# A change to a kernel

A Trainium2 kernel in raw Bass. Each change is traced through the code before it is run; then its result is given, and at the end why.

## The inputs

From the reference program:

~~~python
kernel_name = 'mk_lm_tower_d2_tok_ids1024_r4_f1807c'
~~~

The reference program's inputs, by name, type and shape:

~~~text
x: int32 [2, 1024]
L0_tok_emb: float32 [8000, 256]
L0_tok_Wq: float32 [256, 256]
L0_tok_bq: float32 [256]
L0_tok_Wk: float32 [256, 256]
L0_tok_bk: float32 [256]
L0_tok_Wv: float32 [256, 256]
L0_tok_bv: float32 [256]
L0_tok_Wo: float32 [256, 256]
L0_tok_bo: float32 [256]
L0_attn_Wq: float32 [256, 256]
L0_attn_bq: float32 [256]
L0_attn_Wk: float32 [256, 256]
L0_attn_bk: float32 [256]
L0_attn_Wv: float32 [256, 256]
L0_attn_bv: float32 [256]
L0_attn_Wo: float32 [256, 256]
L0_attn_bo: float32 [256]
L0_attn_Wqs: float32 [3, 16]
L0_attn_bqs: float32 [3]
L0_attn_Wks: float32 [3, 16]
L0_attn_bks: float32 [3]
L0_attn_Wvs: float32 [3, 16]
L0_attn_bvs: float32 [3]
L0_attn_temp: float32 []
L0_ffn_clip_x: float32 [1]
L0_ffn_clip_down: float32 [1]
L0_ffn_w_gate: float32 [704, 256]
L0_ffn_w_up: float32 [704, 256]
L0_ffn_w_down: float32 [256, 704]
L1_attn_norm_weight: float32 [256]
L1_attn_router_w: float32 [8, 256]
L1_attn_router_b: float32 [8]
L1_attn_w_hg: float32 [8, 512, 256]
L1_attn_w_out: float32 [8, 256, 256]
L1_ffn_Wqkv: float32 [6, 256, 3072]
L1_ffn_q_scale: float32 [6, 64]
L1_ffn_k_scale: float32 [6, 64]
L1_ffn_Wo: float32 [6, 1024, 256]
L1_ffn_ln_g: float32 [6, 256]
L1_ffn_ln_b: float32 [6, 256]
L1_ffn_W1: float32 [6, 256, 1364]
L1_ffn_b1: float32 [6, 1364]
L1_ffn_W2: float32 [6, 682, 256]
L1_ffn_b2: float32 [6, 256]
~~~

## The kernel

This version passes the check below. Parts that the changes do not touch are left out, as marked.

~~~python
from contextlib import ExitStack
import numpy as np
import concourse.bass as bass
from concourse import mybir
P = 128
D = 256
BATCH = 2
SEQ = 1024
TOK = BATCH * SEQ
TILES = TOK // P
QT = SEQ // P
DC = D // P
CH = 512
CHUNKS = TOK // CH
HEADS = 16
HD = D // HEADS
VOCAB = 8000
ITERS = BATCH * HEADS
# ... lines 19 to 29 left out
        self.nc, self.ctx, self.ins, self.out = nc, ctx, ins, out
        self.n = 0
    def sem(self, name):
        self.n += 1
        return self.nc.alloc_semaphore(name=f"{name}_{self.n}")
    def sb(self, ctx, name, shape, dt=F32):
        self.n += 1
        return ctx.enter_context(self.nc.sbuf_tensor(f"{name}_{self.n}", shape, dt))
def wait(eng, sem, value):
    if isinstance(value, int) and value <= 0:
        return
    eng.wait_ge(sem, value)
# ... lines 42 to 45 left out
PAIR = 2
# ... lines 47 to 49 left out
        for dst, part in ((qs, blk // 2), (ks, 2 + blk % 2)):
# ... lines 51 to 73 left out
        units = [(ch, which, m) for ch in range(CHUNKS) for which in range(2) for m in range(DC)]
# ... lines 75 to 189 left out
                def split(n):
                    dve.wait_ge(qk_whole, n + 1)
                    dve.wait_ge(qk_high, n + 1)
                    dve.tensor_tensor(low[:, n % OUT_RING, :], whole[:, n % 2, :], high[:, n % OUT_RING, :].bitcast(F32), ALU.subtract).then_inc(qk_low, 1)
# ... lines 194 to 242 left out
def spin_projections(c, V, qs, ks, scratch, loaded, context, w, s, shared, after):
    nc, ins = c.nc, c.ins
    spins = 5
    with ExitStack() as ctx:
# ... lines 247 to 249 left out
        moments = c.sb(ctx, "moments", [P, TILES, 2])
        shifted = c.sb(ctx, "shifted", [P, TILES])
        power = c.sb(ctx, "power", [P, TILES])
        rstd = c.sb(ctx, "rstd", [P, TILES])
# ... lines 254 to 263 left out
        c_turned, c_taken, projected, added = c.sem("c_turned"), c.sem("c_taken"), c.sem("projected"), c.sem("added")
        counted, moments_ready, shift_done, rstd_ready, normed = c.sem("counted"), c.sem("moments_ready"), c.sem("shift_done"), c.sem("rstd_ready"), c.sem("normed")
        x_turned, x_taken = c.sem("x_turned"), c.sem("x_taken")
# ... lines 267 to 270 left out
        spin_done, spin_out, multiplied, crossed = c.sem("spin_done"), c.sem("spin_out"), c.sem("multiplied"), c.sem("crossed")
        spin_high = c.sem("spin_high")
        units = [(ch, which, m) for ch in range(CHUNKS) for which in range(2) for m in range(DC)]
# ... lines 274 to 280 left out
        with nc.Block() as block:
# ... lines 282 to 330 left out
            def _(pe):
                def turn(kind, g):
# ... lines 333 to 338 left out
                    for i in range(PAIR):
                        t = PAIR * g + i
                        for k in range(DC):
                            src = c.X[:, t, k * P:(k + 1) * P] if kind == "x" else context[:, t % QT, t // QT * D + k * P:t // QT * D + (k + 1) * P]
# ... lines 343 to 426 left out
            def _(act):
# ... lines 428 to 441 left out
                def take_query_key(n):
                    ch, which, m = units[n]
                    bias = bqs[:, m:m + 1] if which == 0 else s["bqk"][:, 1, m:m + 1]
# ... lines 445 to 450 left out
                def take_spin(ch, i):
                    act.wait_ge(spin_done, spins * ch + i + 1)
                    wait(act, spin_split, 2 * ch if i else 2 * ch - 1)
                    act.activation(five[:, i, :], c.PS[0:96, 6 + (spins * ch + i) % 2, :], ACT.Identity,
                                   bias=fold_bias[:, i:i + 1], scale=s["factor"][0:96, 0:1] if i == 0 else 1.0).then_inc(spin_out, 1)
# ... lines 456 to 486 left out
            def _(dve):
                def add_output(g):
                    dve.wait_ge(projected, g + 1)
                    dve.tensor_tensor(c.H[:, PAIR * g:PAIR * g + PAIR, :], c.PS[:, 2, :].rearrange("p (t d) -> p t d", t=PAIR),
                                      w["bo"][:, :].rearrange("p (o d) -> p o d", o=1).to_broadcast([P, PAIR, D]), ALU.add).then_inc(added, 1)
                def count(ch):
                    for t in range(4 * ch, 4 * ch + 4):
                        dve.wait_ge(added, t // PAIR + 1)
                        dve.bn_stats(stats[:, t, :], c.H[:, t, :]).then_inc(counted, 1)
                    for t in range(4 * ch, 4 * ch + 4):
                        dve.wait_ge(counted, t + 1)
                        dve.bn_aggr(moments[:, t, :], stats[:, t, :]).then_inc(moments_ready, 1)
                def norm(ch):
                    dve.wait_ge(rstd_ready, ch + 1)
                    for t in range(4 * ch, 4 * ch + 4):
                        dve.tensor_scalar(c.X[:, t, :], c.H[:, t, :], moments[:, t, 0:1], rstd[:, t:t + 1],
                                          ALU.subtract, ALU.mult).then_inc(normed, 1)
                def split(n):
                    dve.wait_ge(qk_whole, n + 1)
                    dve.wait_ge(qk_high, n + 1)
                    dve.tensor_tensor(low[:, n % SPIN_RING, :], whole[:, n % 2, :], high[:, n % SPIN_RING, :].bitcast(F32), ALU.subtract).then_inc(qk_low, 1)
# ... lines 508 to 572 left out
def attentions(c, shared):
    nc = c.nc
    with ExitStack() as outer:
# ... lines 576 to 589 left out
        after = {n: c.sem(n) for n in ("qk_high", "qk_low", "spin_split", "spin_stored")}
        after["stored"] = [c.sem(f"qk_stored{u}") for u in range(SPIN_RING)]
        first = nc.dram_tensor("tok_qk", (4, ITERS, HD, SEQ), F32, kind="Internal").ap()
# ... lines 593 to 618 left out
    ctx = ExitStack()
# ... lines 620 to 640 left out
        at = [k for k, _ in MISC_JOBS].index(kind)
# ... lines 642 to 906 left out
def chained(eng, sem):
    count = [0]
# ... lines 909 to 914 left out
IC = (INNER0 + P - 1) // P
QMAX = 127.0
MAGIC = 1.5 * 2.0 ** 23
EXPERTS = 8
# ... lines 919 to 927 left out
        at = 2 * DC * INNER0 // 2
# ... lines 929 to 981 left out
def join_outputs(c, context, wo, m):
    nc = c.nc
    gate_banks = [(w, j0, k) for w in range(2) for k in range(DC) for j0 in range(0, IC, 4)]
    with ExitStack() as ctx:
        CT = c.sb(ctx, "CT", [P, 2, DC, PAIR * P])
        stats = c.sb(ctx, "stats", [P, TILES, 6])
        moments = c.sb(ctx, "moments", [P, TILES, 2])
        shifted = c.sb(ctx, "shifted", [P, TILES])
        power = c.sb(ctx, "power", [P, TILES])
        rstd = c.sb(ctx, "rstd", [P, TILES])
# ... lines 992 to 996 left out
        diag = c.sb(ctx, "diag", [P, DC, P])
        power_set, diag_ready, w_rounded = c.sem("power_set"), c.sem("diag_ready"), c.sem("w_rounded")
        c_turned, c_taken, projected, added = c.sem("c_turned"), c.sem("c_taken"), c.sem("projected"), c.sem("added")
        counted, moments_ready, shift_done, rstd_ready, normed = c.sem("counted"), c.sem("moments_ready"), c.sem("shift_done"), c.sem("rstd_ready"), c.sem("normed")
        w_turned, w_taken, spread = c.sem("w_turned"), c.sem("w_taken"), c.sem("spread")
        part_done, peak_ready, all_peak, scaled = c.sem("part_done"), c.sem("peak_ready"), c.sem("all_peak"), c.sem("scaled")
        with nc.Block() as block:
# ... lines 1004 to 1070 left out
            def _(act):
# ... lines 1072 to 1092 left out
                for w in range(2):
                    act.activation(wq[:, w, :, :], m.wide[:, w, :, :], ACT.Copy, bias=-MAGIC).then_inc(w_rounded, 1)
                    take_context(2 + w)
                act.activation(dq[:, :, :], m.down[:, :, :], ACT.Copy, bias=-MAGIC).then_inc(w_rounded, 1)
# ... lines 1097 to 1107 left out
                act.activation(m.out_scale[:, :], c.PS[:, 6, 0:D], ACT.Copy)
            @block.vector
            def _(dve):
                def add_output(g):
                    dve.wait_ge(projected, g + 1)
                    at = slice(PAIR * g, PAIR * g + PAIR)
                    dve.tensor_tensor(c.H[:, at, :], c.PS[:, 2 + g % 2, :].rearrange("p (t d) -> p t d", t=PAIR), c.H[:, at, :], ALU.add).then_inc(added, 1)
                def count(ch):
                    for t in range(4 * ch, 4 * ch + 4):
                        dve.wait_ge(added, t // PAIR + 1)
                        dve.bn_stats(stats[:, t, :], c.H[:, t, :]).then_inc(counted, 1)
                    for t in range(4 * ch, 4 * ch + 4):
                        dve.wait_ge(counted, t + 1)
                        dve.bn_aggr(moments[:, t, :], stats[:, t, :]).then_inc(moments_ready, 1)
                def norm(ch):
                    dve.wait_ge(rstd_ready, ch + 1)
                    for t in range(4 * ch, 4 * ch + 4):
                        dve.tensor_scalar(c.X[:, t, :], c.H[:, t, :], moments[:, t, 0:1], rstd[:, t:t + 1],
                                          ALU.subtract, ALU.mult).then_inc(normed, 1)
                    dve.wait_ge(normed, 4 * ch + 4)
                    dve.tensor_reduce(parts[:, ch:ch + 1], c.X[:, 4 * ch:4 * ch + 4, :].rearrange("p t d -> p (t d)"), AX.X, ALU.max,
                                      apply_absolute_value=True).then_inc(part_done, 1)
                for k in range(DC):
                    dve.tensor_scalar(diag[:, k, :], c.ident[:, :], m.dsc[:, 0, k:k + 1], None, ALU.mult).then_inc(diag_ready, 1)
                for ch in range(CHUNKS):
                    add_output(2 * ch)
                    add_output(2 * ch + 1)
                    count(ch)
                    if ch:
                        norm(ch - 1)
                norm(CHUNKS - 1)
                dve.wait_ge(part_done, CHUNKS)
                dve.tensor_reduce(peak[:, 0:1], parts[:, :], AX.X, ALU.max).then_inc(peak_ready, 1)
# ... lines 1141 to 1144 left out
class Mixture:
    def __init__(self, c, ctx):
        self.RT = c.sb(ctx, "RT", [P, DC, TOK])
        self.mixed = c.sb(ctx, "mixed_hg", [P, BATCH, DC, 2 * D])
        self.mixed_out = c.sb(ctx, "mixed_out", [P, BATCH, DC, D])
# ... lines 1150 to 1157 stand in the diff
    with ExitStack() as ctx:
        xq = c.sb(ctx, "xq", [P, 2, 4 * D], BF16)
        xqT = c.sb(ctx, "xqT", [P, 2, DC, CH], BF16)
        hT = c.sb(ctx, "hT", [P, IC, TOK])
        table = c.sb(ctx, "table", [P, 1])
# ... lines 1163 to 1165 left out
        R = c.sb(ctx, "R", [P, 2, PAIR, D])
        gu_scale = c.sb(ctx, "gu_scale", [P, 2, IC])
        both = c.sb(ctx, "both_scales", [P, D])
        h_parts = c.sb(ctx, "h_parts", [P, CHUNKS, 2])
        peak = c.sb(ctx, "peak", [P, 2])
# ... lines 1171 to 1176 stand in the diff
        ones = c.sb(ctx, "ones", [P, P])
        nw = c.sb(ctx, "norm_w", [P, DC])
        rw = c.sb(ctx, "router_w", [P, 2, DC, E])
        rb = c.sb(ctx, "router_b", [P, E])
        mean = c.sb(ctx, "mean", [P, BATCH, DC])
        spread = c.sb(ctx, "mean_spread", [P, DC, P])
        lg = c.sb(ctx, "lg", [P, BATCH, 3, E])
        one = c.sb(ctx, "one", [P, BATCH, 3])
# ... lines 1185 to 1190 stand in the diff
        h_joined, r_ready, r_turned, r_taken, summed = (c.sem(n) for n in "h_joined r_ready r_turned r_taken summed".split())
        mean_ready, logits_done, routed, logits_ready, exped = (c.sem(n) for n in "mean_ready logits_done routed logits_ready exped".split())
        units = [(ch, j) for ch in range(CHUNKS) for j in range(IC)]
        PAIRS = TILES // PAIR
        with nc.Block() as block:
            @block.sync
            def _(sp):
                with nc.allow_non_contiguous_dma(reason="norm column, router columns"):
                    sp.dma_start(nw[:, :], ins["L1_attn_norm_weight"].rearrange("(k p) -> p k", p=P)).then_inc(r_loaded, 16)
                    sp.dma_start(rw[:, 0, :, :], ins["L1_attn_router_w_T"].rearrange("(k p) e -> p k e", p=P)).then_inc(r_loaded, 16)
                    sp.dma_start(rb[:, :], ins["L1_attn_router_b"].rearrange("(o e) -> o e", o=1).to_broadcast([P, E])).then_inc(r_loaded, 16)
                for e in range(E):
                    sp.dma_start(x.whg[:, e, :, :], ins["L1_attn_w_hg_T"][e].rearrange("(k p) n -> p k n", p=P)).then_inc(x.hg_loaded[e], 16)
                for e in range(E):
                    sp.dma_start(x.wout[:, e, :, :], ins["L1_attn_w_out_T"][e].rearrange("(k p) n -> p k n", p=P)).then_inc(x.out_loaded[e], 16)
            @block.gpsimd
            def _(pool):
# ... lines 1208 to 1210 left out
                pool.memset(hT[64:P, IC - 1, :], 0.0).then_inc(cleared, 1)
                pool.wait_ge(cleared, 3)
                pool.wait_ge(peak_ready, 1)
                pool.partition_all_reduce(peak[:, 1:2], peak[:, 0:1], P, bass.bass_isa.ReduceOp.max).then_inc(all_peak, 1)
                def deviations(g):
                    at = slice(PAIR * g, PAIR * g + PAIR)
                    pool.wait_ge(moments_ready, PAIR * g + PAIR)
                    pool.tensor_scalar(small[:, 0, at], moments[:, at, 1], EPS, None, ALU.add).then_inc(pool_step, 1)
# ... lines 1219 to 1224 stand in the diff
                    pool.wait_ge(pool_step, 4 * g + 3)
                    pool.tensor_scalar(small[:, 3, at], small[:, 2, at], RMS_EPS, None, ALU.add).then_inc(pool_step, 1)
                    pool.wait_ge(pool_step, 4 * g + 4)
                    pool.tensor_tensor(rr[:, at], small[:, 3, at], power[:, at], ALU.pow).then_inc(rr_ready, 1)
                def join(g):
                    at = slice(PAIR * g, PAIR * g + PAIR)
                    pool.wait_ge(normed, PAIR * g + PAIR)
                    pool.tensor_tensor(c.H[:, at, :], c.H[:, at, :], c.X[:, at, :], ALU.add).then_inc(h_joined, 1)
                for g in range(PAIRS + 1):
                    if g < PAIRS:
# ... lines 1235 to 1238 left out
            def _(pe):
                def turn(ch):
                    pe.wait_ge(x_rounded, ch + 1)
                    wait(pe, x_taken, ch)
# ... lines 1243 to 1247 left out
                def gate_up(n):
                    ch, j = units[n]
                    rows = rows_of(j, INNER0)
                    pe.wait_ge(x_taken, ch + 1)
# ... lines 1252 to 1266 left out
                def turn_normed(g):
                    pe.wait_ge(r_ready, PAIR * g + PAIR)
                    wait(pe, r_taken, g - 1)
                    for i in range(PAIR):
                        for k in range(DC):
                            mm = pe.transpose(c.PS[:, 2 + g % 2, (PAIR * k + i) * P:(PAIR * k + i + 1) * P], R[:, g % 2, i, k * P:(k + 1) * P], c.ident[:, :])
                    mm.then_inc(r_turned, 1)
                    if g % (PAIRS // BATCH) == 0:
                        wait(pe, mean_ready, DC * (g // (PAIRS // BATCH)))
# ... lines 1276 to 1279 left out
                    mm.then_inc(summed, 1)
                def logits(b):
# ... lines 1282 to 1284 left out
                    for k in range(DC):
                        mm = pe.matmul(c.PS[:, 7, 0:E], spread[:, k, :], rw[:, 1, k, :], start=(k == 0), stop=(k == DC - 1))
# ... lines 1287 to 1289 left out
                for ch in range(CHUNKS):
                    for j in range(IC):
                        gate_up(IC * ch + j)
                        if j == 1 and ch + 1 < CHUNKS:
                            turn(ch + 1)
                for g in range(PAIRS + 3):
                    if g < PAIRS:
                        down(g)
                    if g >= 3:
# ... lines 1299 to 1305 stand in the diff
                    act.wait_ge(x_magic, ch + 1)
                    wait(act, x_turned, ch - 1)
                    act.activation(xq[:, ch % 2, :], c.X[:, 4 * ch:4 * ch + 4, :].rearrange("p t d -> p (t d)"), ACT.Copy, bias=-MAGIC).then_inc(x_rounded, 1)
                def take_x(ch):
                    act.wait_ge(x_turned, ch + 1)
                    wait(act, gate_done, IC * (ch - 1))
                    act.activation(xqT[:, ch % 2, :, :], c.PS[:, 6, :].bitcast(BF16).rearrange("p (k t) -> p k t", k=DC), ACT.Copy).then_inc(x_taken, 1)
                def gated(n):
                    ch, j = units[n]
# ... lines 1315 to 1317 left out
                    act.activation(silu[0:rows, n % 2, :], c.PS[0:rows, 2 * (n % 3), :], ACT.Silu, scale=gu_scale[0:rows, 0, j:j + 1]).then_inc(silu_done, 1)
                def to_integers(g):
                    view = hT[:, :, PAIR * g * P:PAIR * (g + 1) * P]
                    act.activation(view, view, ACT.Copy, scale=m.act_scale[:, 1, 1:2], bias=MAGIC).then_inc(h_magic, 1)
                def round_h(g):
# ... lines 1323 to 1328 stand in the diff
                    wait(act, summed, g - 1)
                    for i in range(PAIR):
                        t = PAIR * g + i
                        act.activation(R[:, g % 2, i, :], c.X[:, t, :], ACT.Copy, scale=rr[:, t:t + 1]).then_inc(r_ready, 1)
                def exponentials(b):
                    act.wait_ge(logits_ready, b + 1)
                    act.activation(lg[:, b, 2, :], lg[:, b, 1, :], ACT.Exp).then_inc(exped, 1)
                act.activation(table[:, :], c.ident[:, 0:1], ACT.Silu)
# ... lines 1337 to 1339 left out
                for ch in range(CHUNKS):
                    for j in range(IC):
                        if j == 1 and ch + 1 < CHUNKS:
                            round_x(ch + 1)
# ... lines 1344 to 1349 stand in the diff
                round_h(0)
                for g in range(PAIRS + 2):
                    if g + 1 < PAIRS:
# ... lines 1353 to 1362 stand in the diff
                    at = c.X[:, 4 * ch:4 * ch + 4, :].rearrange("p t d -> p (t d)")
                    dve.tensor_scalar(at, at, m.act_scale[:, 0, 1:2], QMAX, ALU.mult, ALU.min).then_inc(x_clipped, 1)
                    dve.wait_ge(x_clipped, ch + 1)
                    dve.tensor_scalar(at, at, -QMAX - 1.0, MAGIC, ALU.max, ALU.add).then_inc(x_magic, 1)
                def multiply(n):
                    ch, j = units[n]
                    rows = rows_of(j, INNER0)
                    dve.wait_ge(silu_done, n + 1)
                    dve.scalar_tensor_tensor(out=hT[0:rows, j, ch * CH:(ch + 1) * CH], in0=c.PS[0:rows, 2 * (n % 3) + 1, :],
                                             scalar=gu_scale[0:rows, 1, j:j + 1], in1=silu[0:rows, n % 2, :],
                                             op0=ALU.mult, op1=ALU.mult).then_inc(h_done, 1)
                def largest(ch, part):
                    j0 = IC // 2 * part
                    dve.wait_ge(h_done, IC * ch + j0 + IC // 2)
                    dve.tensor_reduce(h_parts[:, ch, part:part + 1], hT[:, j0:j0 + IC // 2, ch * CH:(ch + 1) * CH], AX.XY, ALU.max,
                                      apply_absolute_value=True).then_inc(h_part, 1)
                def clip_h(g):
                    view = hT[:, :, PAIR * g * P:PAIR * (g + 1) * P]
                    dve.wait_ge(h_magic, g + 1)
                    dve.tensor_scalar(view, view, MAGIC + QMAX, MAGIC - QMAX - 1.0, ALU.min, ALU.max).then_inc(h_clipped, 1)
                def scale_output(g):
                    dve.wait_ge(down_done, g + 1)
                    dve.tensor_tensor(scaled_out[:, g % 2, :, :], c.PS[:, g % 2, :].rearrange("p (t d) -> p t d", t=PAIR),
                                      both[:, :].rearrange("p (o d) -> p o d", o=1).to_broadcast([P, PAIR, D]), ALU.mult).then_inc(out_scaled, 1)
                def add_output(g):
                    at = slice(PAIR * g, PAIR * g + PAIR)
                    dve.wait_ge(out_scaled, g + 1)
                    dve.tensor_tensor(c.H[:, at, :], c.H[:, at, :], scaled_out[:, g % 2, :, :], ALU.add).then_inc(ffn_added, 1)
                def count(g):
                    dve.wait_ge(ffn_added, g + 1)
                    for t in range(PAIR * g, PAIR * g + PAIR):
                        dve.bn_stats(stats[:, t, :], c.H[:, t, :]).then_inc(counted, 1)
# ... lines 1395 to 1405 stand in the diff
                        ins_ = dve.tensor_scalar(x.RT[:, k, PAIR * g * P:PAIR * (g + 1) * P], c.PS[:, 2 + g % 2, PAIR * k * P:PAIR * (k + 1) * P],
                                                 nw[:, k:k + 1], None, ALU.mult)
                    ins_.then_inc(r_taken, 1)
                def mean_of(b):
                    dve.wait_ge(summed, (b + 1) * (PAIRS // BATCH))
                    for k in range(DC):
                        dve.tensor_scalar(mean[:, b, k:k + 1], c.PS[:, 4 + k, 0:1], 1.0 / SEQ, None, ALU.mult).then_inc(route[b], 1)
                    dve.wait_ge(route[b], 2)
                    wait(dve, logits_done, b)
                    for k in range(DC):
                        dve.tensor_scalar(spread[:, k, :], ones[:, :], mean[:, b, k:k + 1], None, ALU.mult).then_inc(mean_ready, 1)
                def logits(b):
                    dve.wait_ge(logits_done, b + 1)
                    dve.tensor_tensor(lg[:, b, 0, :], c.PS[:, 7, 0:E], rb[:, :], ALU.add).then_inc(routed, 1)
                    dve.wait_ge(routed, b + 1)
                    dve.tensor_reduce(one[:, b, 0:1], lg[:, b, 0, :], AX.X, ALU.max).then_inc(route[b], 1)
                    dve.wait_ge(route[b], 3)
                    dve.tensor_scalar(lg[:, b, 1, :], lg[:, b, 0, :], one[:, b, 0:1], None, ALU.subtract).then_inc(logits_ready, 1)
                def shares(b):
                    dve.wait_ge(exped, b + 1)
                    dve.tensor_reduce(one[:, b, 1:2], lg[:, b, 2, :], AX.X, ALU.add).then_inc(route[b], 1)
                    dve.wait_ge(route[b], 4)
                    dve.reciprocal(one[:, b, 2:3], one[:, b, 1:2]).then_inc(route[b], 1)
                    dve.wait_ge(route[b], 5)
                    dve.tensor_scalar(x.share[:, b, :], lg[:, b, 2, :], one[:, b, 2:3], None, ALU.mult).then_inc(route[b], 1)
                route = [c.sem("route0"), c.sem("route1")]
                clip_x(0)
                dve.tensor_scalar(gu_scale[:, :, :], m.up_scale[:, :, :], m.act_scale[:, 0, 0:1], None, ALU.mult).then_inc(gu_ready, 1)
                for ch in range(1, CHUNKS):
                    clip_x(ch)
                dve.wait_ge(r_loaded, 48)
                for k in range(DC):
# ... lines 1438 to 1440 left out
                for ch in range(CHUNKS):
# ... lines 1442 to 1446 left out
                dve.wait_ge(h_part, 2 * CHUNKS)
# ... lines 1448 to 1455 left out
                for g in range(PAIRS + 4):
                    if g + 1 < PAIRS:
                        clip_h(g + 1)
                    if g < PAIRS:
# ... lines 1460 to 1476 stand in the diff
    E = EXPERTS
    with ExitStack() as ctx:
        hT = c.sb(ctx, "hT", [P, DC, TOK])
        keep = c.sb(ctx, "keep", [P, 2, SEQ])
# ... lines 1481 to 1487 stand in the diff
        power = c.sb(ctx, "power", [P, TILES])
# ... lines 1489 to 1502 stand in the diff
            @block.sync
            def _(sp):
                for ch in range(CHUNKS):
                    sp.wait_ge(added, 2 * ch + 2)
                    sp.dma_start(spilled[:, 4 * ch:4 * ch + 4, :], c.H[:, 4 * ch:4 * ch + 4, :]).then_inc(spill_done, 16)
                sp.wait_ge(spill_done, 16 * CHUNKS)
# ... lines 1509 to 1545 stand in the diff
                                at = b * SEQ + half * CH
                                mm = pe.matmul(c.PS[:, 4 * (n % 2) + 2 * w + half, :], x.mixed[:, b, k, w * D + o * P:w * D + (o + 1) * P],
                                               x.RT[:, k, at:at + CH], start=(k == 0), stop=(k == DC - 1))
                    mm.then_inc(hg_done, 1)
                def output(g):
# ... lines 1551 to 1587 stand in the diff
                    wait(act, scanned, n - 1)
                    act.activation(sig[:, n % 2, :], bank(n, 0), ACT.Sigmoid).then_inc(hg_sig, 1)
# ... lines 1590 to 1655 stand in the diff
LIN = LH * LD
WINDOW = 64
INNER1 = 682
W2C = (INNER1 + P - 1) // P
PAIRS = LH // 2
# ... lines 1661 to 1663 left out
GATE_AT = 64
def local_layers(c, spilled):
    nc, ins = c.nc, c.ins
    with ExitStack() as ctx:
        Y = c.X
        H = c.sb(ctx, "H_back", [P, TILES, D])
        V = c.sb(ctx, "V", [P, 2, LIN])
        Vw = c.sb(ctx, "V_window", [P, 3, LIN])
        kT = c.sb(ctx, "kT", [P, PAIRS, WINDOW + 4 * P])
        qT = c.sb(ctx, "qT", [P, 2, PAIRS * P])
# ... lines 1674 to 1677 left out
        oT = c.sb(ctx, "oT", [P, 2, PAIRS * P])
# ... lines 1679 to 1708 left out
        rstd = c.sb(ctx, "rstd", [P, 1])
# ... lines 1710 to 1716 left out
        S = {n: c.sem(n) for n in names}
        def some(name, count=2):
# ... lines 1719 to 1722 left out
        ss_ready, cos_done, swp_done, summed, rotated = some("ss_ready"), some("cos_done"), some("swp_done"), some("summed"), some("rotated")
# ... lines 1724 to 1784 left out
        with nc.Block() as block:
            @block.sync
            def _(sp):
# ... lines 1788 to 1878 left out
                first = (0, 0, 0)
# ... lines 1880 to 1979 left out
                    pool.tensor_tensor(rstd[:, :], vare[:, :], power[:, 0:1], ALU.pow).then_inc(S["rstd_ready"], 1)
# ... lines 1981 to 2016 left out
            def _(pe):
                def transpose_x(tile):
                    n, j, ly = tile
                    area_free(pe, T_JOBS, "x", 0, n, T_BANKS)
                    bank = turned("x", 0, j)
# ... lines 2022 to 2038 left out
                def transpose_q(tile, half):
                    n, j, ly = tile
                    area_free(pe, T_JOBS, "qt", half, n, T_BANKS)
                    bank = turned("qt", half, j)
# ... lines 2043 to 2047 left out
                def transpose_k(tile, half):
                    n, j, ly = tile
                    area_free(pe, T_JOBS, "kt", half, n, T_BANKS)
                    bank = turned("kt", half, j)
# ... lines 2052 to 2056 left out
                def scores(tile, u):
                    n, j, ly = tile
                    first = j % QT == 0
# ... lines 2060 to 2075 left out
                def transpose_p(tile, q):
                    n, j, ly = tile
                    area_free(pe, T_JOBS, "p", q, n, T_BANKS)
                    bank = turned("p", q, j)
# ... lines 2080 to 2083 left out
                def weigh(tile, u):
                    n, j, ly = tile
                    area_free(pe, T_JOBS, "o", u, n, T_BANKS)
                    bank = turned("o", u, j)
# ... lines 2088 to 2111 left out
                def transpose_xn(tile):
                    n, j, ly = tile
                    area_free(pe, T_JOBS, "xn", 0, n, T_BANKS)
                    bank = turned("xn", 0, j)
# ... lines 2116 to 2119 left out
                def ffn_in(tile, part):
# ... lines 2121 to 2126 left out
                    bank = wide("f", part, j)
# ... lines 2128 to 2201 left out
            def _(act):
# ... lines 2203 to 2216 left out
                def take_qk(tile, w, half):
# ... lines 2218 to 2223 left out
                    src = wide("qk"[w], half, j)
# ... lines 2225 to 2239 left out
                def take_k(tile, half):
# ... lines 2241 to 2243 left out
                    src = turned("kt", half, j).rearrange("p (i t) -> p i t", i=4)
# ... lines 2245 to 2263 left out
                def exponentials(tile, q):
                    n, j, ly = tile
                    act.wait_ge(neg_done[q], n + 1)
                    wait(act, sums_ready[q], n)
                    for i in range(4):
                        h = 4 * q + i
                        src = probs[:, h, :]
                        ins_ = act.activation(probs[:, h, :], src, ACT.Exp, bias=neg[:, h:h + 1], accum_out=psum_[:, h:h + 1])
                    ins_.then_inc(exp_done[q], 1)
                def gelu(tile, part):
# ... lines 2274 to 2277 left out
                    bank = wide("f", (0, 2)[part], j)
# ... lines 2279 to 2281 left out
                    else:
                        act.activation(hg[:, 4, :], bank[:, 0:P], ACT.Gelu, bias=b1[:, W2C + 4:W2C + 5])
                        ins_ = act.activation(hg[0:TAIL1, 5, :], bank[GATE_AT:GATE_AT + TAIL1, 2 * P:3 * P], ACT.Gelu,
                                              bias=b1[GATE_AT:GATE_AT + TAIL1, W2C + 5:W2C + 6])
# ... lines 2286 to 2330 left out
            def _(dve):
# ... lines 2332 to 2377 left out
                def maxima(tile, q):
# ... lines 2379 to 2381 left out
                    src = probs[:, 4 * q:4 * q + 4, :]
# ... lines 2383 to 2401 left out
                def moments(tile, part):
# ... lines 2403 to 2410 left out
                def moments_ready(tile):
# ... lines 2412 to 2428 left out
                def gate(tile, part):
# ... lines 2430 to 2434 left out
                    bank = wide("f", part + 1, j)
# ... lines 2436 to 2522 left out
        c.PS = ctx.enter_context(nc.psum_tensor("PS", [P, 8, CH], F32))
        c.ident = c.sb(ctx, "ident", [P, P])
        c.identb = c.sb(ctx, "identb", [P, P], BF16)
        c.X = c.sb(ctx, "X", [P, TILES, D])
        spilled = nc.dram_tensor("spilled", (P, TILES, D), F32, kind="Internal").ap()
        with ExitStack() as first:
            c.H = c.sb(first, "H", [P, TILES, D])
# ... lines 2530 to 2538 left out
def rotary_tables():
    half = np.arange(0, LD, 2, dtype=np.float32)
# ... lines 2541 to 2546 left out
    scale = base[None, :].astype(np.float64) ** power[:, None].astype(np.float64)
    scale = np.concatenate([scale, scale], -1)
# ... lines 2549 to 2551 left out
def layouts(inputs):
# ... lines 2553 to 2584 left out
    for w in range(2):
        for f in range(W2C):
            part = a["L1_ffn_b1"][:, w * INNER1 + f * P:w * INNER1 + min((f + 1) * P, INNER1)]
# ... lines 2588 to 2590 left out
    norm = [a[f"L1_ffn_ln_{name}"].reshape(LAYERS, DC, P).transpose(0, 2, 1) for name in "gb"]
# ... lines 2592 to 2609 left out
~~~

## The check

Each version is built for the chip and then run in the instruction-level simulator with its race detector on. The run must end, and the outputs must be finite and agree with the reference within bounds. A version can fail by a data race, a semaphore race, a deadlock, NaN or inf, wrong values, a read of memory that it has not written, or a refusal by the build. The simulator fills memory that was never written with NaN and refuses most reads of bytes that still belong to an earlier tile.

## Change 1, to the kernel above

~~~diff
--- before.py
+++ after.py
@@ -1150,8 +1150,39 @@
         self.whg = c.sb(ctx, "whg", [P, EXPERTS, DC, 2 * D])
         self.wout = c.sb(ctx, "wout", [P, EXPERTS, DC, D])
         self.share = c.sb(ctx, "share", [P, BATCH, EXPERTS])
+        self.diag = c.sb(ctx, "share_diag", [P, EXPERTS, P])
+        self.mixed_in, self.diag_ready = c.sem("mixed_in"), c.sem("diag_ready")
+        self.blended, self.blend_taken = c.sem("blended"), c.sem("blend_taken")
         self.hg_loaded = [c.sem(f"hg_loaded{e}") for e in range(EXPERTS)]
         self.out_loaded = [c.sem(f"out_loaded{e}") for e in range(EXPERTS)]
+    def mix(self, dve, n, first=0, last=EXPERTS):
+        b, o = n // DC, n % DC
+        dst = self.mixed[:, b, :, :].rearrange("p k (w i) -> p k w i", w=2)[:, :, :, o * P:(o + 1) * P]
+        for e in range(first, last):
+            if n == 0:
+                dve.wait_ge(self.hg_loaded[e], 16)
+            src = self.whg[:, e, :, :].rearrange("p k (w i) -> p k w i", w=2)[:, :, :, o * P:(o + 1) * P]
+            if e == 0:
+                dve.tensor_scalar(dst, src, self.share[:, b, 0:1], None, ALU.mult).then_inc(self.mixed_in, 1)
+            else:
+                dve.wait_ge(self.mixed_in, EXPERTS * n + e)
+                dve.scalar_tensor_tensor(out=dst, in0=src, scalar=self.share[:, b, e:e + 1], in1=dst, op0=ALU.mult, op1=ALU.add).then_inc(self.mixed_in, 1)
+    def set_diagonals(self, dve, c, b):
+        wait(dve, self.blended, b)
+        dve.tensor_tensor(self.diag[:, :, :], c.ident[:, :].rearrange("p (o f) -> p o f", o=1).to_broadcast([P, EXPERTS, P]),
+                          self.share[:, b, :].rearrange("p (e o) -> p e o", o=1).to_broadcast([P, EXPERTS, P]), ALU.mult).then_inc(self.diag_ready, 1)
+    def blend(self, pe, c, b, bank, part):
+        pe.wait_ge(self.diag_ready, b + 1)
+        k, half = part // 2, part % 2
+        for e in range(EXPERTS // 2 * half, EXPERTS // 2 * (half + 1)):
+            if b == 0 and k == 0:
+                pe.wait_ge(self.out_loaded[e], 16)
+            mm = pe.matmul(c.PS[:, bank, k * D:(k + 1) * D], self.diag[:, e, :], self.wout[:, e, k, :], start=(e == 0), stop=(e == EXPERTS - 1))
+        if part == 3:
+            mm.then_inc(self.blended, 1)
+    def take_blend(self, act, c, b, bank):
+        act.wait_ge(self.blended, b + 1)
+        act.activation(self.mixed_out[:, b, :, :], c.PS[:, bank, :].rearrange("p (k d) -> p k d", k=DC), ACT.Copy).then_inc(self.blend_taken, 1)
 def feed_forward(c, m, x):
     nc, ins = c.nc, c.ins
     E = EXPERTS
@@ -1171,6 +1202,8 @@
         stats = c.sb(ctx, "stats", [P, TILES, 6])
         moments = c.sb(ctx, "moments", [P, TILES, 2])
         small = c.sb(ctx, "small", [P, 4, TILES])
+        offset = c.sb(ctx, "offset", [P, 2, TILES])
+        table2 = c.sb(ctx, "table2", [P, 1])
         power = c.sb(ctx, "power", [P, TILES])
         rstd = c.sb(ctx, "rstd", [P, TILES])
         rr = c.sb(ctx, "rr", [P, TILES])
@@ -1185,6 +1218,7 @@
         r_loaded, cleared, weighted = c.sem("r_loaded"), c.sem("cleared"), c.sem("weighted")
         x_clipped, x_magic, x_rounded, x_turned, x_taken = c.sem("x_clipped"), c.sem("x_magic"), c.sem("x_rounded"), c.sem("x_turned"), c.sem("x_taken")
         gu_ready, gate_done, silu_done, h_done, h_part = c.sem("gu_ready"), c.sem("gate_done"), c.sem("silu_done"), c.sem("h_done"), c.sem("h_part")
+        offset_step = c.sem("offset_step")
         peak_ready, all_peak, scaled = c.sem("peak_ready"), c.sem("all_peak"), c.sem("scaled")
         h_magic, h_clipped, h_rounded, down_done, out_scaled, ffn_added = (c.sem(n) for n in "h_magic h_clipped h_rounded down_done out_scaled ffn_added".split())
         counted, moments_ready, pool_step, rstd_ready, rr_ready, normed = (c.sem(n) for n in "counted moments_ready pool_step rstd_ready rr_ready normed".split())
@@ -1219,6 +1253,9 @@
                     pool.wait_ge(pool_step, 4 * g + 1)
                     pool.tensor_tensor(rstd[:, at], small[:, 0, at], power[:, at], ALU.pow).then_inc(rstd_ready, 1)
                     pool.wait_ge(rstd_ready, g + 1)
+                    pool.tensor_tensor(offset[:, 0, at], moments[:, at, 0], rstd[:, at], ALU.mult).then_inc(offset_step, 1)
+                    pool.wait_ge(offset_step, 2 * g + 1)
+                    pool.tensor_scalar(offset[:, 1, at], offset[:, 0, at], -1.0, None, ALU.mult).then_inc(offset_step, 1)
                     pool.tensor_tensor(small[:, 1, at], moments[:, at, 1], rstd[:, at], ALU.mult).then_inc(pool_step, 1)
                     pool.wait_ge(pool_step, 4 * g + 2)
                     pool.tensor_tensor(small[:, 2, at], small[:, 1, at], rstd[:, at], ALU.mult).then_inc(pool_step, 1)
@@ -1299,7 +1336,12 @@
                         turn_normed(g - 3)
                     if g == PAIRS // BATCH + 3:
                         logits(0)
+                    if g == PAIRS:
+                        pe.wait_ge(x_taken, CHUNKS)
+                    if g >= PAIRS:
+                        x.blend(pe, c, 0, 6, g - PAIRS)
                 logits(1)
+                x.blend(pe, c, 0, 6, 3)
             @block.scalar
             def _(act):
                 def round_x(ch):
@@ -1323,6 +1365,10 @@
                     act.wait_ge(h_clipped, g + 1)
                     wait(act, down_done, g - 1)
                     act.activation(hq[:, g % 2, :, :], hT[:, :, PAIR * g * P:PAIR * (g + 1) * P], ACT.Copy, bias=-MAGIC).then_inc(h_rounded, 1)
+                def norm(g):
+                    act.wait_ge(offset_step, 2 * g + 2)
+                    for t in range(PAIR * g, PAIR * g + PAIR):
+                        act.activation(c.X[:, t, :], c.H[:, t, :], ACT.Identity, bias=offset[:, 1, t:t + 1], scale=rstd[:, t:t + 1]).then_inc(normed, 1)
                 def norm_again(g):
                     act.wait_ge(rr_ready, g + 1)
                     act.wait_ge(normed, PAIR * g + PAIR)
@@ -1344,6 +1390,7 @@
                         gated(IC * ch + j)
                         if j == 3 and ch + 1 < CHUNKS:
                             take_x(ch + 1)
+                act.activation(table2[:, :], c.ident[:, 0:1], ACT.Exp)
                 act.wait_ge(scaled, 2)
                 to_integers(0)
                 to_integers(1)
@@ -1353,10 +1400,14 @@
                         round_h(g + 1)
                     if g + 2 < PAIRS:
                         to_integers(g + 2)
+                    if 1 <= g <= PAIRS:
+                        norm(g - 1)
                     if g >= 2:
                         norm_again(g - 2)
-                exponentials(0)
+                    if g == PAIRS - 1:
+                        exponentials(0)
                 exponentials(1)
+                x.take_blend(act, c, 0, 6)
             @block.vector
             def _(dve):
                 def clip_x(ch):
@@ -1395,11 +1446,6 @@
                     for t in range(PAIR * g, PAIR * g + PAIR):
                         dve.wait_ge(counted, t + 1)
                         dve.bn_aggr(moments[:, t, :], stats[:, t, :]).then_inc(moments_ready, 1)
-                def norm(g):
-                    dve.wait_ge(rstd_ready, g + 1)
-                    for t in range(PAIR * g, PAIR * g + PAIR):
-                        dve.tensor_scalar(c.X[:, t, :], c.H[:, t, :], moments[:, t, 0:1], rstd[:, t:t + 1],
-                                          ALU.subtract, ALU.mult).then_inc(normed, 1)
                 def take_normed(g):
                     dve.wait_ge(r_turned, g + 1)
                     for k in range(DC):
@@ -1460,17 +1506,23 @@
                         scale_output(g)
                         add_output(g)
                         count(g)
-                    if 1 <= g <= PAIRS:
-                        norm(g - 1)
+                    if g == PAIRS:
+                        x.mix(dve, 0, 0, 2)
                     if g >= 4:
                         take_normed(g - 4)
+                    if g == PAIRS // BATCH + 2:
+                        mean_of(0)
                     if g == PAIRS // BATCH + 3:
-                        mean_of(0)
-                    if g == PAIRS // BATCH + 4:
                         logits(0)
+                    if g == PAIRS - 1:
+                        shares(0)
+                        x.set_diagonals(dve, c, 0)
+                    if g >= PAIRS:
+                        x.mix(dve, 0, 2 + 2 * (g - PAIRS), min(4 + 2 * (g - PAIRS), E))
                 mean_of(1)
+                x.mix(dve, 1, 0, 1)
                 logits(1)
-                shares(0)
+                x.mix(dve, 1, 1, 3)
                 shares(1)
 def recurrence(c, x, spilled):
     nc = c.nc
@@ -1481,7 +1533,6 @@
         gate = c.sb(ctx, "gate", [P, 2, SEQ])
         sig = c.sb(ctx, "sig_hidden", [P, 2, SEQ])
         value = c.sb(ctx, "value", [P, 2, SEQ])
-        product = c.sb(ctx, "product", [P, 2, DC, D])
         stats = c.sb(ctx, "stats", [P, TILES, 6])
         moments = c.sb(ctx, "moments", [P, TILES, 2])
         shifted = c.sb(ctx, "shifted", [P, TILES])
@@ -1489,14 +1540,14 @@
         rstd = c.sb(ctx, "rstd", [P, TILES])
         table = c.sb(ctx, "table", [P, 1])
         offset = c.sb(ctx, "offset", [P, 2, TILES])
-        diag = c.sb(ctx, "share_diag", [P, E, P])
-        mixed_in, multiplied, summed = c.sem("mixed_in"), c.sem("multiplied"), c.sem("summed")
-        diag_ready, blended, blend_taken, normed = c.sem("diag_ready"), c.sem("blended"), c.sem("blend_taken"), c.sem("normed")
-        hg_done, hg_sig, hg_step, scanned = c.sem("hg_done"), c.sem("hg_sig"), c.sem("hg_step"), c.sem("scanned")
+        normed = c.sem("normed")
+        hg_done, hg_sig, valued, gated, scanned = (c.sem(n) for n in "hg_done hg_sig valued gated scanned".split())
         out_done, added, spill_done = c.sem("out_done"), c.sem("added"), c.sem("spill_done")
         power_set, counted, moments_ready, shift_done = (c.sem(n) for n in "power_set counted moments_ready shift_done".split())
         units = [(b, k) for b in range(BATCH) for k in range(DC)]
         PAIRS = TILES // PAIR
+        groups = [range(0, 4), range(4, 8), range(8, 12), range(12, 14), range(14, 16)]
+        OUT_BANKS = (0, 1, 3)
         def bank(n, w):
             return c.PS[:, 4 * (n % 2) + 2 * w:4 * (n % 2) + 2 * w + 2, :].rearrange("p b t -> p (b t)")
         with nc.Block() as block:
@@ -1509,37 +1560,25 @@
             @block.gpsimd
             def _(pool):
                 pool.memset(power[:, :], -0.5).then_inc(power_set, 1)
-                for e in range(1, E):
-                    pool.wait_ge(multiplied, e + 1)
-                    wait(pool, summed, e - 1)
-                    pool.tensor_tensor(x.mixed_out[:, 1, :, :], x.mixed_out[:, 1, :, :], product[:, e % 2, :, :], ALU.add).then_inc(summed, 1)
                 pool.wait_ge(power_set, 1)
-                for ch in range(CHUNKS):
-                    at = slice(4 * ch, 4 * ch + 4)
-                    pool.wait_ge(moments_ready, 4 * ch + 4)
+                for n, group in enumerate(groups):
+                    at = slice(group[0], group[-1] + 1)
+                    pool.wait_ge(moments_ready, group[-1] + 1)
                     pool.tensor_scalar(shifted[:, at], moments[:, at, 1], EPS, None, ALU.add).then_inc(shift_done, 1)
-                    pool.wait_ge(shift_done, 4 * ch + 1)
+                    pool.wait_ge(shift_done, 4 * n + 1)
                     pool.tensor_tensor(rstd[:, at], shifted[:, at], power[:, at], ALU.pow).then_inc(shift_done, 1)
-                    pool.wait_ge(shift_done, 4 * ch + 2)
+                    pool.wait_ge(shift_done, 4 * n + 2)
                     pool.tensor_tensor(offset[:, 0, at], moments[:, at, 0], rstd[:, at], ALU.mult).then_inc(shift_done, 1)
-                    pool.wait_ge(shift_done, 4 * ch + 3)
+                    pool.wait_ge(shift_done, 4 * n + 3)
                     pool.tensor_scalar(offset[:, 1, at], offset[:, 0, at], -1.0, None, ALU.mult).then_inc(shift_done, 1)
             @block.tensor
             def _(pe):
-                def blend_output():
-                    pe.wait_ge(diag_ready, 1)
-                    for e in range(E):
-                        pe.wait_ge(x.out_loaded[e], 16)
-                    for k in range(DC):
-                        for e in range(E):
-                            mm = pe.matmul(c.PS[:, 4, k * D:(k + 1) * D], diag[:, e, :], x.wout[:, e, k, :], start=(e == 0), stop=(e == E - 1))
-                    mm.then_inc(blended, 1)
                 def hidden_gate(n):
                     b, o = units[n]
-                    pe.wait_ge(mixed_in, E * (n + 1))
-                    wait(pe, hg_step, 2 * (n - 2) + 1)
-                    if n == 1:
-                        pe.wait_ge(blend_taken, 1)
+                    pe.wait_ge(x.mixed_in, E * (n + 1))
+                    if n >= 2:
+                        pe.wait_ge(valued, n - 1)
+                        pe.wait_ge(hg_sig, 3 * (n - 2) + 3)
                     for w in range(2):
                         for half in range(2):
                             for k in range(DC):
@@ -1551,37 +1590,30 @@
                     b = PAIR * g // QT
                     if g % (PAIRS // BATCH) == 0:
                         pe.wait_ge(scanned, DC * b + DC)
-                        if b == 0:
-                            pe.wait_ge(blend_taken, 1)
-                        else:
-                            pe.wait_ge(summed, E - 1)
-                    if g < 2:
-                        pe.wait_ge(hg_step, 2 * 2 + 1)
-                    wait(pe, added, g - 1)
+                        pe.wait_ge(x.blend_taken, b + 1)
+                    if g == 0:
+                        pe.wait_ge(valued, 3)
+                        pe.wait_ge(hg_sig, 3 * 3)
+                    wait(pe, added, g - 2)
                     for i in range(PAIR):
                         t = PAIR * g + i
                         for k in range(DC):
-                            mm = pe.matmul(c.PS[:, g % 2, i * D:(i + 1) * D], hT[:, k, t * P:(t + 1) * P], x.mixed_out[:, b, k, :],
+                            mm = pe.matmul(c.PS[:, OUT_BANKS[g % 3], i * D:(i + 1) * D], hT[:, k, t * P:(t + 1) * P], x.mixed_out[:, b, k, :],
                                            start=(k == 0), stop=(k == DC - 1))
                     mm.then_inc(out_done, 1)
-                blend_output()
                 for n in range(len(units)):
                     hidden_gate(n)
-                for g in range(PAIRS):
+                output(0)
+                output(1)
+                for part in range(4):
+                    x.blend(pe, c, 1, 2, part)
+                for g in range(2, PAIRS):
                     output(g)
             @block.scalar
             def _(act):
-                def weigh_output(e):
-                    act.wait_ge(x.out_loaded[e], 16)
-                    if e == 0:
-                        dst = x.mixed_out[:, 1, :, :]
-                    else:
-                        wait(act, summed, e - 2)
-                        dst = product[:, e % 2, :, :]
-                    act.activation(dst, x.wout[:, e, :, :], ACT.Copy, scale=x.share[:, 1, e:e + 1]).then_inc(multiplied, 1)
-                def norm(ch):
-                    act.wait_ge(shift_done, 4 * ch + 4)
-                    for t in range(4 * ch, 4 * ch + 4):
+                def norm(n):
+                    act.wait_ge(shift_done, 4 * n + 4)
+                    for t in groups[n]:
                         act.activation(c.X[:, t, :], c.H[:, t, :], ACT.Identity, bias=offset[:, 1, t:t + 1], scale=rstd[:, t:t + 1]).then_inc(normed, 1)
                 def sigmoids(n):
                     act.wait_ge(hg_done, n + 1)
@@ -1590,66 +1622,53 @@
                     act.activation(gate[:, n % 2, :], bank(n, 1), ACT.Sigmoid).then_inc(hg_sig, 1)
                     act.activation(keep[:, n % 2, :], bank(n, 1), ACT.Sigmoid, scale=-1.0).then_inc(hg_sig, 1)
                 act.activation(table[:, :], c.ident[:, 0:1], ACT.Sigmoid)
-                for e in range(E // 2):
-                    weigh_output(e)
-                act.wait_ge(blended, 1)
-                act.activation(x.mixed_out[:, 0, :, :], c.PS[:, 4, :].rearrange("p (k d) -> p k d", k=DC), ACT.Copy).then_inc(blend_taken, 1)
-                sigmoids(0)
-                for e in range(E // 2, E):
-                    weigh_output(e)
-                for n in range(1, len(units)):
+                for n in range(len(units)):
                     sigmoids(n)
-                for ch in range(CHUNKS):
-                    norm(ch)
+                x.take_blend(act, c, 1, 2)
+                for n in range(len(groups)):
+                    norm(n)
             @block.vector
             def _(dve):
-                def mix(n):
+                def value_of(n):
                     b, o = units[n]
-                    dst = x.mixed[:, b, :, :].rearrange("p k (w i) -> p k w i", w=2)[:, :, :, o * P:(o + 1) * P]
-                    for e in range(E):
-                        if n == 0:
-                            dve.wait_ge(x.hg_loaded[e], 16)
-                        src = x.whg[:, e, :, :].rearrange("p k (w i) -> p k w i", w=2)[:, :, :, o * P:(o + 1) * P]
-                        if e == 0:
-                            dve.tensor_scalar(dst, src, x.share[:, b, 0:1], None, ALU.mult).then_inc(mixed_in, 1)
-                        else:
-                            dve.wait_ge(mixed_in, E * n + e)
-                            dve.scalar_tensor_tensor(out=dst, in0=src, scalar=x.share[:, b, e:e + 1], in1=dst, op0=ALU.mult, op1=ALU.add).then_inc(mixed_in, 1)
+                    dve.wait_ge(hg_sig, 3 * n + 1)
+                    dve.scalar_tensor_tensor(out=value[:, n % 2, :], in0=bank(n, 0), scalar=0.5, in1=sig[:, n % 2, :],
+                                             op0=ALU.add, op1=ALU.max).then_inc(valued, 1)
                 def scan(n):
                     b, o = units[n]
                     dve.wait_ge(hg_sig, 3 * n + 3)
-                    dve.scalar_tensor_tensor(out=value[:, n % 2, :], in0=bank(n, 0), scalar=0.5, in1=sig[:, n % 2, :],
-                                             op0=ALU.add, op1=ALU.max).then_inc(hg_step, 1)
-                    dve.wait_ge(hg_step, 2 * n + 1)
-                    dve.tensor_tensor(value[:, n % 2, :], value[:, n % 2, :], gate[:, n % 2, :], ALU.mult).then_inc(hg_step, 1)
-                    dve.wait_ge(hg_step, 2 * n + 2)
+                    dve.wait_ge(valued, n + 1)
+                    dve.tensor_tensor(value[:, n % 2, :], value[:, n % 2, :], gate[:, n % 2, :], ALU.mult).then_inc(gated, 1)
+                    dve.wait_ge(gated, n + 1)
                     dve.tensor_tensor_scan(hT[:, o, b * SEQ:(b + 1) * SEQ], keep[:, n % 2, :], value[:, n % 2, :], 0.0,
                                            ALU.mult, ALU.add).then_inc(scanned, 1)
                 def add_output(g):
                     dve.wait_ge(out_done, g + 1)
                     at = slice(PAIR * g, PAIR * g + PAIR)
-                    dve.tensor_tensor(c.H[:, at, :], c.PS[:, g % 2, :].rearrange("p (t d) -> p t d", t=PAIR), c.H[:, at, :], ALU.add).then_inc(added, 1)
-                def count(ch):
-                    dve.wait_ge(added, 2 * ch + 2)
-                    for t in range(4 * ch, 4 * ch + 4):
+                    dve.tensor_tensor(c.H[:, at, :], c.PS[:, OUT_BANKS[g % 3], :].rearrange("p (t d) -> p t d", t=PAIR), c.H[:, at, :], ALU.add).then_inc(added, 1)
+                def count(n):
+                    dve.wait_ge(added, groups[n][-1] // PAIR + 1)
+                    for t in groups[n]:
                         dve.bn_stats(stats[:, t, :], c.H[:, t, :]).then_inc(counted, 1)
-                    for t in range(4 * ch, 4 * ch + 4):
+                    for t in groups[n]:
                         dve.wait_ge(counted, t + 1)
                         dve.bn_aggr(moments[:, t, :], stats[:, t, :]).then_inc(moments_ready, 1)
-                dve.tensor_tensor(diag[:, :, :], c.ident[:, :].rearrange("p (o f) -> p o f", o=1).to_broadcast([P, E, P]),
-                                  x.share[:, 0, :].rearrange("p (e o) -> p e o", o=1).to_broadcast([P, E, P]), ALU.mult).then_inc(diag_ready, 1)
-                mix(0)
-                mix(1)
-                mix(2)
+                x.mix(dve, 1, 3, E)
+                x.mix(dve, 2)
+                value_of(0)
                 scan(0)
-                mix(3)
+                x.mix(dve, 3)
+                value_of(1)
                 scan(1)
+                value_of(2)
                 scan(2)
+                x.set_diagonals(dve, c, 1)
+                value_of(3)
                 scan(3)
-                for ch in range(CHUNKS):
-                    add_output(2 * ch)
-                    add_output(2 * ch + 1)
-                    count(ch)
+                for n, group in enumerate(groups):
+                    for g in range(group[0] // PAIR, group[-1] // PAIR + 1):
+                        add_output(g)
+                    count(n)
 LAYERS = 6
 LH = 16
 LD = 64
~~~

### Trace

1. Hunks in order.
- `Mixture`: gains `share_diag` [P, 8, 128], semaphores `mixed_in`, `diag_ready`, `blended`, `blend_taken`, and the methods `mix`, `set_diagonals`, `blend`, `take_blend`.
- `feed_forward` allocations: `offset`, `table2`, `offset_step`.
- Pool: two offset instructions per pair.
- PE: blend parts 0 to 3 into bank 6.
- ACT: takes over `norm`; adds an Exp table touch; `exponentials(0)` moves to g == 7; `take_blend` comes last.
- DVE: loses `norm`; `mean_of(0)`, `logits(0)`, `shares(0)` move up; `set_diagonals` and parts of `mix` are added.
- `recurrence`: `product` and `diag` removed; `valued` and `gated` replace `hg_step`; five tile groups; output banks (0, 1, 3); blend of batch 1 in bank 2.

2. Pool offsets. `offset[:, 0, at]` reads `rstd` after `pool.wait_ge(rstd_ready, g + 1)`. The negation waits `offset_step >= 2g+1`, and ACT's `norm` waits `2g+2`. For g=0 these are 1 and 2; for g=7, 15 and 16. Each pair adds two, so the counts agree. `bias` and `scale` are [P, 1] operands, which ACTIVATE takes. `norm_again` waits `normed`, and so does `join`, before H is changed. These reads close.

3. Does the moved routing deadlock? PAIRS = 8.
- DVE g=6: `mean_of(0)` waits `summed >= 4`, which is `turn_normed(3)` at PE g=6, after `down(6)`. That needs `norm_again(3)` from ACT g=5. ACT g=5 needs `count(4)` from DVE g=4 and `clip_h(6)` from DVE g=5. Both precede.
- PE g=7: `turn_normed(4)` waits `mean_ready >= 2`, which DVE g=6 gives, and `r_ready` from `norm_again(4)` at ACT g=6. Then `logits(0)` runs.
- DVE g=7: `logits(0)` takes that. ACT g=7 runs `norm(6)`, `norm_again(5)` (which needs `summed >= 4`), then `exponentials(0)`. DVE `shares(0)` follows on `exped >= 1`.

No cycle appears in the printed lines.

4. Now `shares(0)` and its new neighbour at DVE g=7:
`dve.tensor_scalar(x.share[:, b, :], lg[:, b, 2, :], one[:, b, 2:3], None, ALU.mult).then_inc(route[b], 1)`
The next DVE instruction is in `set_diagonals`:
`wait(dve, self.blended, b)`, then `dve.tensor_tensor(self.diag[:, :, :], ... self.share[:, b, :]..., ALU.mult)`.

With b=0, `wait` returns at once, since the value is 0. Counting `route[0]`: `mean_of` gives 2, the maximum 3, the sum 4, the reciprocal 5, the share 6. The last printed wait is `dve.wait_ge(route[b], 5)`, for the reciprocal. Does anything wait for 6? No printed line does; `mix` and `set_diagonals` do not use `route` at all.

Both instructions stand on DVE, so does queue order suffice? The Trainium skill's VectorE page says the drain does not make a same-engine read-after-write safe, and reports stale reads with no semaphore between two consecutive operations. The kernel's own chain waits 3, 4 and 5 for just such steps. In the old code the readers of `share` stood in `recurrence`, in a later Block; the move puts the read beside its write. So the read of `share[:, 0, :]` is unordered with its write on every schedule. This is a data race.

5. The readers that follow. At g=8, `x.mix(dve, 0, 0, 2)` reads `share[:, 0, 0:1]`. It waits `hg_loaded[0]`, a DMA count, and for e=1 `mixed_in`; neither carries the completion of the share write. By then DVE has waited on nothing that follows that write. So `mix` holds the same gap, less sharply.

Batch 1 is different: `shares(1)` ends the DVE program of the block, and `set_diagonals(dve, c, 1)` and `mix` for batch 1 run in the next Block, as the old readers did.

6. PE blend. `pe.wait_ge(x_taken, CHUNKS)` frees bank 6 from the x transposes. The printed banks otherwise in use are 0 to 5 and 7. Parts 0 and 1 fill columns 0:256 for e 0 to 3 and 4 to 7; parts 2 and 3 fill 256:512. The `start` at part 2 clears the bank's bits, but the first group is complete by then, so its data stays. Parts 0 and 1 wait all eight `out_loaded`. `blended` rises once, at part 3, and `take_blend` waits 1. The matmul attaches the increment, and matmuls complete in order. This closes.

7. `mix` counts. For n=0 the ranges 0–2, 2–4, 4–6, 6–8 give eight increments; g=11 gives the empty range 8–8. For n=1, e=0 gives 9, e=1 waits 9, e=2 waits 10, and the recurrence's e=3 waits 11. All agree.

8. Recurrence. `hidden_gate(2)` waits `valued >= 1` and `hg_sig >= 3`, freeing banks 0 to 3; `hidden_gate(3)` waits 2 and 6. `output(0)` waits `valued >= 3` and `hg_sig >= 9`, so unit 2 is out of banks 0 to 3. The blend in bank 2 follows on PE and waits `diag_ready >= 2`, from DVE after `scan(2)`. `output(3)` reuses bank 0 after `added >= 1`. `output(4)` needs `blend_taken >= 2`, which ACT gives after `sigmoids(3)`. The groups cover tiles 0 to 15, and `shift_done` rises four per group. No cycle and no bank overlap.

9. Space. Inside `feed_forward` the new buffers add 4096 + 128 + 4 bytes per partition. The full total stands partly in left-out lines and cannot be formed; nothing printed shows an overflow.

10. Weighing. The unordered pair of step 4 is present on every schedule: the writer of `share[:, 0, :]` and its immediate reader `set_diagonals` with no wait for `route[0] >= 6`. The race detector is expected to report it first. A build refusal over space is the lesser, unproved alternative. The forecast is a data race on `share`.

Verdict before the run: it fails with a data race (chance of passing: 7 in 100).

### Result

The version failed with a data race.

~~~text
RaceCondition: Single-core race (core 0)
READ(share_218) without proper synchronization with prior op WRITE(share_218) which is DVE instruction #1585, but this READ is only synchronized with DVE instructions through #1584.
Prior Instruction I-10804 : DVE TensorScalarPtr wait:S[route0_307]>=5 out=[dt.float32@share_218_set:[[16, 128], [1, 8]]] in=[dt.float32@lg_266_set+16:[[48, 128], [1, 8]], dt.float32@one_267_set+2:[[6, 128], [1, 1]]] op0=AluOpType.mult reverse0=False op1=AluOpType.bypass reverse1=False apply_transpose=False is_tensor_scalar_addr=False is_scalar_tensor_tensor=False is_tensor_tensor_scan=False negate_second_output=False  update:S[route0_307]++1
Current Instruction I-10805 : DVE TensorTensor out=[dt.float32@share_diag_219_set:[[1024, 128], [1, 1024]]] in=[dt.float32@ident_1_set:[[128, 128], [0, 8], [1, 128]], dt.float32@share_218_set:[[16, 128], [1, 8], [0, 128]]] op=AluOpType.mult  update:S[diag_ready_221]++1
~~~

## Trying a fix

Step 4 found it. Prior write #1585 is `shares(0)` writing `share_218`, with `wait:S[route0_307]>=5` and one increment. The reader I-10805 is `set_diagonals`, ordered only through #1584, the reciprocal. The repair must wait for count 6 between them, which also orders the later `mix` reads of step 5.

~~~diff
--- before.py
+++ after.py
@@ -1517,4 +1517,5 @@
                     if g == PAIRS - 1:
                         shares(0)
+                        dve.wait_ge(route[0], 6)
                         x.set_diagonals(dve, c, 0)
                     if g >= PAIRS:
~~~

`route[0]` receives two increments from the mean and one each from maximum, sum, reciprocal and share, so it reaches exactly 6 before the new wait and cannot stall it. No buffer is added. Batch 0 readers in both blocks follow the wait; batch 1 readers stand beyond the block's end, as before the change. The remaining risk is a second fault, hidden by the first, in the reordered blend, norm or output banks, partly in left-out lines. Chance of passing: 85 in 100.

The patched version passed the check.

The check confirms that the wait for 6 closes the reported pair and that no second fault showed; the patched version was not run on a chip. It cures the fault and gives up only the unordered overlap of the share write and its reader. "The repair must wait for count 6" is too strict: a separate counter on the share write would also do. No run tests the `mix` reads alone.

## Why change 1 failed

The rule that decides the case comes from the message, and the Trainium skill's VectorE page agrees: the drain between operations does not make a same-engine read-after-write safe. Before the change `shares(0)` and `shares(1)` ended the DVE program of `feed_forward`'s Block, and the readers of `share` ran in the next Block, in `recurrence`.

On a chip. Consecutive operations were measured reading stale data on trn2, so a chip would likely take stale shares into the diagonals (not run).

The trace in hindsight. Step 4 decided it and holds: it counted `route[0]` to 6, found no wait above 5, and saw that the wait on `blended` vanishes for b=0.

Step 5 goes too far on `mixed_in`: its first increment comes from the e=0 instruction, which stands behind the share write in the same DVE queue, so in the message's counting ("through" an instruction) the e=1 wait does cover that write, and only the e=0 read is left bare. The recounts agree: `mixed_in` gives 8 for n=0 and 9 to 11 around n=1, `offset_step` 15 and 16 for the last pair, `share_diag` 4096 bytes.

Step 5's gap in `mix` is not in the message; in the patched version the one new wait stands before those reads as well. The build refusal over space that step 9 could not exclude is settled: the program was built and ran. Step 3 relied in part on left-out lines for freedom from deadlock; the patched version, with the same order plus the wait, ends.

To carry over. When a change moves a reader from a later Block to just behind its writer on the Vector engine, check that an explicit drain stands between them or that some wait between them counts, directly or through another engine, the writer's own increment or that of a compute instruction behind it in the same queue, and drop from the count any `wait` whose value is 0 or less and so emits nothing.
